# A change to a kernel

A Trainium2 kernel in Tile for eight cores. Each change is traced through the code before it is run; then its result is given, and at the end why.

## The inputs

From the reference program:

~~~python
kernel_name = 'mk_xattn_ffn_d1_seqx_r4_3b9cda'
~~~

The reference program's inputs, by name, type and shape, before any split over the cores:

~~~text
x: bfloat16 [8, 256, 512]
ctx_2048: bfloat16 [8, 256, 512]
mask_Bx1x2048_fk1: bfloat16 [8, 1, 512]
L0_xattn_Wq: bfloat16 [256, 256]
L0_xattn_bq: bfloat16 [256]
L0_xattn_Wk: bfloat16 [256, 256]
L0_xattn_bk: bfloat16 [256]
L0_xattn_Wv: bfloat16 [256, 256]
L0_xattn_bv: bfloat16 [256]
L0_ffn_router_w: bfloat16 [8, 512]
L0_ffn_shared_gate: bfloat16 [352, 512]
L0_ffn_shared_up: bfloat16 [352, 512]
L0_ffn_shared_down: bfloat16 [512, 352]
L0_ffn_w_gate: bfloat16 [8, 352, 512]
L0_ffn_w_up: bfloat16 [8, 352, 512]
L0_ffn_w_down: bfloat16 [8, 512, 352]
~~~

## The kernel

This version passes the check below.

~~~python
from contextlib import ExitStack
import concourse.bass as bass
import concourse.tile as tile
from concourse import mybir
from concourse.kernels.custom_comms.mesh import tile_mesh_allgather_device
AF = mybir.ActivationFunctionType
ALU = mybir.AluOpType
F32 = mybir.dt.float32
BF = mybir.dt.bfloat16
ENG = mybir.EngineType
P = 128
C = 256
T = 512
H = 16
D = 16
E = 8
I = 352
CH = (0, 128, 224)
KC = (P, 96, P)
CAP = 64
def input_shard_spec():
    ax = ("core_a", "core_b", "hbm")
    return {
        "x": (ax, None, None),
        "ctx_2048": (ax, None, None),
        "mask_Bx1x2048_fk1": (ax, None, None),
    }
def kernel(tc, ins, outs):
    nc = tc.nc
    x = ins["x"][0]
    ctx = ins["ctx_2048"][0]
    mask = ins["mask_Bx1x2048_fk1"][0]
    out = outs[0]
    with ExitStack() as st:
        cst = st.enter_context(tc.sbuf_pool(name="cst", bufs=1))
        wp = st.enter_context(tc.sbuf_pool(name="wp", bufs=1))
        act = st.enter_context(tc.sbuf_pool(name="act", bufs=1))
        wk = st.enter_context(tc.sbuf_pool(name="wk", bufs=2))
        pw = st.enter_context(tc.sbuf_pool(name="pw", bufs=3))
        ps_s = st.enter_context(tc.psum_pool(name="ps_s", bufs=5))
        ps_o = st.enter_context(tc.psum_pool(name="ps_o", bufs=1))
        ps_m = st.enter_context(tc.psum_pool(name="ps_m", bufs=2))
        x_sb = act.tile([P, 2, T], BF, name="x_sb")
        c_sb = act.tile([P, 2, T], BF, name="c_sb")
        rows = cst.tile([1, 3 * C + T], BF, name="rows")
        par = cst.tile([1, 2, P], BF, name="par")
        colf = cst.tile([P, 10], F32, name="colf")
        bqp = cst.tile([P, 1], F32, name="bqp")
        ones = cst.tile([P, P], BF, name="ones")
        rw_sb = cst.tile([E, T], BF, name="rw_sb")
        mhalf = cst.tile([P, 2], F32, name="mhalf")
        wT = {n: wp.tile([P, 2, C], BF, name="wT" + n) for n in "kqv"}
        qp = act.tile([P, 4, T], BF, name="qp")
        kp = act.tile([P, 2, T], BF, name="kp")
        va = act.tile([P, 4, H, 32], BF, name="va")
        qin = act.tile([P, 2, T], BF, name="qin")
        xin = act.tile([P, 4, 2, P], BF, name="xin")
        rw9 = cst.tile([P, 4, 9], BF, name="rw9")
        nsrw = cst.tile([P, E], F32, name="nsrw")
        warm = cst.tile([P, T], BF, name="warm")
        bvr = rows[:, 2 * C:3 * C]
        mrow = rows[:, 3 * C:3 * C + T]
        mTf = colf[:, 4:8]
        on2 = act.tile([P, 2, 4, 2, P], BF, name="on2")
        res = act.tile([P, 2, T], F32, name="res")
        osb = act.tile([P, 2, T], BF, name="osb")
        every = [act.tile([P, 8, T], BF, name=f"every{i}") for i in range(2)]
        wg = [wp.tile([P, 4, 2 * I], BF, name=f"wg{p}") for p in range(4)] + [wp.tile([P, 4, I], BF, name="wg4")]
        wu = [wp.tile([P, 4, 2 * I], BF, name=f"wu{p}") for p in range(4)] + [wp.tile([P, 4, I], BF, name="wu4")]
        wd = [wp.tile([P, 3, 2 * T], BF, name=f"wd{p}") for p in range(4)] + [wp.tile([P, 3, T], BF, name="wd4")]
        def load_w(p):
            if p == 4:
                sg, su, sd = ins["L0_ffn_shared_gate"], ins["L0_ffn_shared_up"], ins["L0_ffn_shared_down"]
            else:
                sg, su = (ins[n][2 * p:2 * p + 2].rearrange("e i h -> (e i) h") for n in ("L0_ffn_w_gate", "L0_ffn_w_up"))
                sd = ins["L0_ffn_w_down"][2 * p:2 * p + 2].rearrange("e h i -> (e h) i")
            nc.sync.dma_start_transpose(out=wg[p][:], in_=sg[:, :])
            nc.sync.dma_start_transpose(out=wu[p][:], in_=su[:, :])
            nc.sync.dma_start_transpose(out=wd[p][:, 0:2, :], in_=sd[:, 0:256])
            nc.sync.dma_start_transpose(out=wd[p][:, 2:3, :], in_=sd[:, 224:352])
        st.enter_context(tc.manual_schedule(engines={ENG.PE, ENG.Pool, ENG.SP, ENG.DVE, ENG.Activation}))
        nc.sync.dma_start(out=x_sb[:], in_=x.rearrange("(k p) t -> p k t", p=P))
        nc.scalar.dma_start(out=c_sb[:], in_=ctx.rearrange("(k p) t -> p k t", p=P))
        for n in "kqv":
            nc.sync.dma_start_transpose(out=wT[n][:], in_=ins["L0_xattn_W" + n][:, :])
        nc.scalar.dma_start(out=rw_sb[:], in_=ins["L0_ffn_router_w"][:, :])
        for p in (4, 0, 1, 2, 3):
            load_w(p)
        ident = cst.tile([P, P], BF, name="ident")
        triu = cst.tile([P, P], BF, name="triu")
        iot = cst.tile([P, E, CAP], BF, name="iot")
        nc.vector.memset(warm[:], 0.0)
        nc.vector.memset(ones[:], 1.0)
        nc.vector.memset(mhalf[:], -0.5)
        nc.vector.memset(rw9[:, :, 8:9], 1.0 / T)
        nc.vector.memset(par[:], 0.0)
        nc.vector.memset(va[:], 0.0)
        for q in range(2):
            nc.vector.memset(par[:, q, :].rearrange("p (j q d) -> p j q d", q=2, d=D)[:, :, q, :], 1.0)
        nc.gpsimd.dma_start(out=rows[:, 0:C], in_=ins["L0_xattn_bk"].rearrange("(o c) -> o c", o=1))
        nc.gpsimd.dma_start(out=rows[:, C:2 * C], in_=ins["L0_xattn_bq"].rearrange("(o c) -> o c", o=1))
        nc.gpsimd.dma_start(out=mrow, in_=mask[:, :])
        nc.gpsimd.dma_start(out=bvr, in_=ins["L0_xattn_bv"].rearrange("(o c) -> o c", o=1))
        nc.gpsimd.memset(ident[:], 1.0)
        nc.gpsimd.affine_select(out=ident[:], in_=ident[:], pattern=[[-1, P]], base=0,
                                channel_multiplier=1, compare_op=ALU.is_equal, fill=0.0)
        s6 = wk.tile([P, 2, 6], F32, name="s6a")
        mva = wk.tile([P, 2, 2], F32, name="mva")
        rsa = wk.tile([P, 2], F32, name="rsa")
        for k in range(2):
            nc.vector.bn_stats(out=s6[:, k, :], in_=x_sb[:, k, :])
        for k in range(2):
            nc.vector.bn_aggr(out=mva[:, k, :], in_=s6[:, k, :])
        nc.vector.tensor_scalar(out=rsa[:].unsqueeze(2), in0=mva[:, :, 1:2], scalar1=1e-5, scalar2=None, op0=ALU.add)
        nc.gpsimd.tensor_tensor(out=rsa[:], in0=rsa[:], in1=mhalf[:], op=ALU.pow)
        nc.gpsimd.memset(triu[:], 1.0)
        nc.gpsimd.affine_select(out=triu[:], in_=triu[:], pattern=[[1, P]], base=0,
                                channel_multiplier=-1, compare_op=ALU.is_ge, fill=0.0)
        nc.gpsimd.iota(iot[:], pattern=[[0, E], [1, CAP]], base=1, channel_multiplier=0,
                       allow_small_or_imprecise_dtypes=True)
        PRO, ATT, TAIL = range(3)
        phase = [PRO, 0]
        def mt(shape, dt):
            phase[1] += 1
            if phase[0] == ATT or phase[0] == TAIL and phase[1] % 7 >= 5:
                return ps_m.tile(shape, dt, name="m")
            return ps_s.tile(shape, dt, name="s")
        def evac(dst, src, n):
            if phase[0] == TAIL and n % 2 == 0:
                nc.scalar.copy(out=dst, in_=src)
            else:
                nc.vector.tensor_copy(dst, src)
        def dummy(n, w=T):
            pt = mt([P, T], F32)
            for _ in range(n):
                nc.tensor.matmul(pt[:, 0:w], lhsT=warm[:, 0:P], rhs=warm[:, 0:w], start=True, stop=True)
        def cols():
            pt = mt([P, T], F32)
            srcs = [rows[:, n * P:(n + 1) * P] for n in range(4)] + [mrow[:, n * P:(n + 1) * P] for n in range(4)] + [par[:, q, :] for q in range(2)]
            for n, r in enumerate(srcs):
                nc.tensor.matmul(pt[:, n:n + 1], lhsT=r, rhs=ones[0:1, 0:1], start=True, stop=True)
            nc.vector.tensor_copy(colf[:], pt[:, 0:10])
            nc.vector.tensor_tensor(out=bqp[:], in0=colf[:, 2:3], in1=colf[:, 8:9], op=ALU.mult)
        def xtrans():
            pt = mt([P, 4, 2, P], BF)
            for m in range(2):
                for t4 in range(4):
                    nc.tensor.transpose(pt[:, t4, m, :], x_sb[:, m, t4 * P:(t4 + 1) * P], ident[:])
            nc.scalar.copy(out=xin[:], in_=pt[:])
        def proj(n, src, f):
            pt = mt([P, T], F32)
            for k in range(2):
                nc.tensor.matmul(pt[:], lhsT=wT[n][:, k, f * P:(f + 1) * P], rhs=src[:, k, :], start=(k == 0), stop=(k == 1))
            return pt
        def projk(f):
            pt = proj("k", c_sb, f)
            nc.vector.tensor_scalar(out=kp[:, f, :], in0=pt[:], scalar1=colf[:, f:f + 1], scalar2=None, op0=ALU.add)
        def projq(f):
            pt = proj("q", qin, f)
            for q in range(2):
                if f == 0 and q == 0:
                    nc.scalar.activation(out=qp[:, 0, :], in_=pt[:], func=AF.Identity, scale=colf[:, 8:9], bias=bqp[:])
                else:
                    nc.vector.tensor_scalar(out=qp[:, 2 * f + q, :], in0=pt[:], scalar1=colf[:, 2 + f:3 + f],
                                            scalar2=colf[:, 8 + q:9 + q], op0=ALU.add, op1=ALU.mult)
        def vproj(sc):
            pt = mt([P, T], F32)
            for k in range(2):
                nc.tensor.matmul(pt[:, 0:C], lhsT=c_sb[:, k, sc * P:(sc + 1) * P], rhs=wT["v"][:, k, :],
                                 start=(k == 0), stop=False)
            nc.tensor.matmul(pt[:, 0:C], lhsT=ones[0:1, :], rhs=bvr, start=False, stop=True)
            nc.vector.tensor_scalar(out=va[:, sc, :, 0:16], in0=pt[:, 0:C].rearrange("p (h d) -> p h d", d=D),
                                    scalar1=mTf[:, sc:sc + 1], scalar2=None, op0=ALU.mult)
            nc.vector.tensor_copy(va[:, sc, :, 16:17], mTf[:, sc:sc + 1].unsqueeze(2).to_broadcast([P, H, 1]))
        def rwprep():
            rps = mt([P, 4, E], BF)
            for k in range(4):
                nc.tensor.transpose(rps[:, k, :], rw_sb[:, k * P:(k + 1) * P], ident[0:E, 0:E])
            nc.vector.tensor_copy(rw9[:, :, 0:E], rps[:])
        def rwsum():
            pt = mt([P, T], F32)
            for k in range(4):
                nc.tensor.matmul(pt[:, 0:E], lhsT=ones[:], rhs=rw9[:, k, 0:E], start=(k == 0), stop=(k == 3))
            nc.vector.tensor_scalar(out=nsrw[:], in0=pt[:, 0:E], scalar1=-1.0, scalar2=None, op0=ALU.mult)
        pes, ots = {}, {}
        ahead = []
        def busy(n):
            if not ahead:
                ahead.append(ps_s.tile([P, T], F32, name="s"))
            for _ in range(n):
                nc.tensor.matmul(ahead[0][:], lhsT=warm[:, 0:P], rhs=warm[:], start=True, stop=True)
        def scores(i):
            g, sc = divmod(i, 4)
            pe = pes[i] = pw.tile([P, 4, T], BF, name="pe")
            for j in range(4):
                sps = ahead.pop() if ahead else ps_s.tile([P, T], F32, name="s")
                nc.tensor.matmul(sps[:], lhsT=kp[32 * j:32 * j + 32, g // 2, sc * P:(sc + 1) * P],
                                 rhs=qp[32 * j:32 * j + 32, g, :], start=True, stop=True)
                nc.scalar.activation(out=pe[:, j, :], in_=sps[:], func=AF.Exp, scale=0.25)
        def av(i):
            g, sc = divmod(i, 4)
            f, q = divmod(g, 2)
            if sc == 0:
                ots[g] = ps_o.tile([P, 4, 4, 32], F32, name="o")
            ot, pe = ots[g], pes.pop(i)
            for j in range(4):
                for t4 in range(4):
                    nc.tensor.matmul(ot[:, t4, j, :], lhsT=pe[:, j, t4 * P:(t4 + 1) * P], rhs=va[:, sc, 8 * f + 2 * j + q, :],
                                     start=(sc == 0 and j == 0 and t4 == 0), stop=(sc == 3 and j == 3 and t4 == 3),
                                     skip_group_check=True)
            if sc == 3:
                rc = wk.tile([P, 4, 4, 1], F32, name="rc")
                of = wk.tile([P, 4, 4, D], F32, name="of")
                nc.vector.tensor_scalar(out=rc[:], in0=ot[:, :, :, 16:17], scalar1=1e-37, scalar2=None, op0=ALU.max)
                nc.vector.reciprocal(rc[:], rc[:])
                nc.vector.tensor_tensor(out=rc[:], in0=rc[:], in1=mTf.unsqueeze(2).unsqueeze(3).to_broadcast([P, 4, 4, 1]), op=ALU.mult)
                nc.vector.tensor_tensor(out=of[:], in0=ot[:, :, :, 0:16], in1=rc[:].to_broadcast([P, 4, 4, D]), op=ALU.mult)
                hi, lo = (on2[:, n, :, f, :].rearrange("p k (j q d) -> p k j q d", q=2, d=D)[:, :, :, q, :] for n in range(2))
                nc.vector.tensor_copy(hi, of[:])
                nc.vector.tensor_tensor(out=lo, in0=of[:], in1=hi, op=ALU.subtract)
        def ffn_tile(m):
            lgs = wk.tile([P, 9], F32, name="lgs")
            lgm = wk.tile([P, E], F32, name="lgm")
            mx = wk.tile([P, 8], F32, name="mx")
            nm = wk.tile([P, 1], F32, name="nm")
            msk = wk.tile([P, E], BF, name="msk")
            pr = wk.tile([P, E], F32, name="pr")
            sm = wk.tile([P, 1], F32, name="sm")
            cbh = wk.tile([P, E], BF, name="cbh")
            posm = wk.tile([P, E], BF, name="posm")
            s6 = wk.tile([P, 6], F32, name="s6")
            mv = wk.tile([P, 2], F32, name="mv")
            rs = wk.tile([P, 1], F32, name="rs")
            rs1 = wk.tile([P, 1], F32, name="rs1")
            nmr = wk.tile([P, 1], F32, name="nmr")
            xb = wk.tile([P, T], BF, name="xb")
            xT = wk.tile([P, 4, P], BF, name="xT")
            oh = wk.tile([P, E, CAP], BF, name="oh")
            ohc = wk.tile([P, E, CAP], BF, name="ohc")
            ohT = wk.tile([P, 4, P], BF, name="ohT")
            xg = wk.tile([P, 4, E * CAP], BF, name="xg")
            ths = wk.tile([P, 3, P], F32, name="ths")
            hs = wk.tile([P, 3, P], BF, name="hs")
            ysb = wk.tile([P, 4, T], BF, name="ysb")
            st8 = {}
            def A():
                xa = st8["xa"] = mt([P, T], F32)
                lg = mt([P, T], F32)
                nc.tensor.matmul(xa[:], lhsT=ident[:], rhs=x_sb[:, m, :], start=True, stop=False, skip_group_check=True)
                for n in range(2):
                    for t4 in range(4):
                        nc.tensor.matmul(xa[:, t4 * P:(t4 + 1) * P], lhsT=on2[:, n, t4, m, :], rhs=ident[:], start=False,
                                         stop=(n == 1), skip_group_check=True)
                for n in range(3):
                    for t4 in range(4):
                        lhsT = xin[:, t4, m, :] if n == 0 else on2[:, n - 1, t4, m, :]
                        nc.tensor.matmul(lg[:, 0:9], lhsT=lhsT, rhs=rw9[:, t4, :], start=(n == 0 and t4 == 0), stop=(n == 2 and t4 == 3))
                nc.vector.bn_stats(out=s6[:], in_=xa[:])
                nc.vector.tensor_copy(lgs[:], lg[:, 0:9])
                nc.vector.bn_aggr(out=mv[:], in_=s6[:])
                nc.vector.scalar_tensor_tensor(out=lgm[:], in0=nsrw[:], scalar=lgs[:, 8:9], in1=lgs[:, 0:E], op0=ALU.mult, op1=ALU.add)
                nc.vector.tensor_scalar(out=rs[:], in0=mv[:, 1:2], scalar1=1e-5, scalar2=None, op0=ALU.add)
                nc.gpsimd.tensor_tensor(out=rs[:], in0=rs[:], in1=mhalf[:, 0:1], op=ALU.pow)
                nc.vector.max(out=mx[:], in_=lgm[:])
                nc.vector.tensor_scalar(out=msk[:], in0=lgm[:], scalar1=mx[:, 1:2], scalar2=None, op0=ALU.is_ge)
            def B():
                xa = st8["xa"]
                pp = mt([P, T], F32)
                nc.tensor.matmul(pp[:, 0:E], lhsT=triu[:], rhs=msk[:], start=True, stop=True)
                nc.vector.tensor_tensor(out=posm[:], in0=pp[:, 0:E], in1=msk[:], op=ALU.mult)
                nc.vector.tensor_tensor(out=oh[:], in0=iot[:], in1=posm[:].unsqueeze(2).to_broadcast([P, E, CAP]), op=ALU.is_equal)
                nc.vector.tensor_scalar(out=xb[:], in0=xa[:], scalar1=mv[:, 0:1], scalar2=rs[:], op0=ALU.subtract, op1=ALU.mult)
                nc.vector.tensor_scalar(out=rs1[:], in0=rs[:], scalar1=1.0, scalar2=None, op0=ALU.add)
                nc.vector.scalar_tensor_tensor(out=nmr[:], in0=mv[:, 0:1], scalar=-1.0, in1=rs[:], op0=ALU.mult, op1=ALU.mult)
                nc.vector.scalar_tensor_tensor(out=nm[:], in0=mx[:, 0:1], scalar=-1.0, in1=rs[:], op0=ALU.mult, op1=ALU.mult)
                if m:
                    nc.scalar.activation(out=res[:, m, :], in_=xa[:], func=AF.Identity, scale=rs1[:], bias=nmr[:])
                else:
                    nc.vector.tensor_scalar(out=res[:, m, :], in0=xa[:], scalar1=rs1[:], scalar2=nmr[:], op0=ALU.mult, op1=ALU.add)
            def C():
                xtp = mt([P, 4, P], BF)
                for t4 in range(4):
                    nc.tensor.transpose(xtp[:, t4, :], xb[:, t4 * P:(t4 + 1) * P], ident[:])
                evac(xT[:], xtp[:], 0)
            def G(n):
                for k in (2 * n, 2 * n + 1):
                    gx = mt([P, T], F32)
                    nc.tensor.matmul(gx[:], lhsT=xb[:, k * P:(k + 1) * P], rhs=oh[:].rearrange("p e c -> p (e c)"), start=True, stop=True)
                    evac(xg[:, k, :], gx[:], k + 1)
            def W():
                nc.scalar.activation(out=pr[:], in_=lgm[:], func=AF.Exp, bias=nm[:], scale=rs[:], accum_out=sm[:])
                nc.vector.reciprocal(sm[:], sm[:])
                nc.vector.scalar_tensor_tensor(out=cbh[:], in0=pr[:], scalar=sm[:], in1=msk[:], op0=ALU.mult, op1=ALU.mult)
                nc.vector.tensor_tensor(out=ohc[:], in0=oh[:], in1=cbh[:].unsqueeze(2).to_broadcast([P, E, CAP]), op=ALU.mult)
            def shared(w):
                dst = mt([P, 3, P], F32)
                for j in range(3):
                    for k in range(4):
                        nc.tensor.matmul(dst[:, j, :], lhsT=w[:, k, CH[j]:CH[j] + P], rhs=xT[:, k, :], start=(k == 0), stop=(k == 3))
                return dst
            def S1():
                gs = shared(wg[4])
                nc.scalar.activation(out=ths[:], in_=gs[:], func=AF.Tanh, scale=0.5)
            def S2():
                us = shared(wu[4])
                nc.vector.scalar_tensor_tensor(out=hs[:], in0=ths[:], scalar=1.0, in1=us[:], op0=ALU.add, op1=ALU.mult)
            def ex(e):
                p, h = divmod(e, 2)
                if h == 0:
                    st8[p] = wk.tile([P, 2, 3, CAP], BF, name="he")
                gu = mt([P, 2, 3, CAP], F32)
                for w_i, w in enumerate((wg[p], wu[p])):
                    for j in range(3):
                        for k in range(4):
                            nc.tensor.matmul(gu[:, w_i, j, :], lhsT=w[:, k, h * I + CH[j]:h * I + CH[j] + P],
                                             rhs=xg[:, k, e * CAP:(e + 1) * CAP], start=(k == 0), stop=(k == 3))
                th = wk.tile([P, 3, CAP], F32, name="th")
                nc.scalar.activation(out=th[:], in_=gu[:, 0], func=AF.Tanh, scale=0.5)
                nc.vector.scalar_tensor_tensor(out=st8[p][:, h], in0=th[:], scalar=1.0, in1=gu[:, 1], op0=ALU.add, op1=ALU.mult)
            def O():
                otp = mt([P, 4, P], BF)
                for p4 in range(4):
                    nc.tensor.transpose(otp[:, p4, :], ohc[:, 2 * p4:2 * p4 + 2, :].rearrange("p e c -> p (e c)"), ident[:])
                nc.vector.tensor_copy(ohT[:], otp[:])
            def dn(p):
                yp = mt([P, T], F32)
                for j in range(3):
                    for h in range(2):
                        nc.tensor.matmul(yp[h * 64:h * 64 + 64, :], lhsT=st8[p][0:KC[j], h, j, :],
                                         rhs=wd[p][0:KC[j], j, h * T:(h + 1) * T], start=(j == 0), stop=(j == 2))
                evac(ysb[:, p, :], yp[:], p + 1)
            def Z():
                acc = mt([P, T], F32)
                for p in (0, 1, 2, 4, 3):
                    if p < 4:
                        nc.tensor.matmul(acc[:], lhsT=ohT[:, p, :], rhs=ysb[:, p, :], start=(p == 0), stop=(p == 3))
                        continue
                    for j in range(3):
                        nc.tensor.matmul(acc[:], lhsT=hs[0:KC[j], j, :], rhs=wd[4][0:KC[j], j, :], start=False, stop=False)
                nc.vector.scalar_tensor_tensor(out=osb[:, m, :], in0=acc[:], scalar=0.5, in1=res[:, m, :], op0=ALU.mult, op1=ALU.add)
            table = dict(A=A, B=B, C=C, G0=lambda: G(0), G1=lambda: G(1), W=W, S1=S1, S2=S2, O=O, Z=Z)
            for e in range(E):
                table[f"e{e}"] = lambda e=e: ex(e)
            for p in range(4):
                table[f"d{p}"] = lambda p=p: dn(p)
            return table
        def send(m):
            tile_mesh_allgather_device(tc, every[m][:], osb[:, m, :], "R p f -> S p R f", replica_groups=[list(range(8))])
            nc.sync.dma_start(out=out[:, m * P:(m + 1) * P, :].rearrange("r p f -> p r f"), in_=every[m][:])
        tiles = ffn_tile(0), ffn_tile(1)
        def run(names):
            for name in names.split():
                tiles[int(name[-1])][name[:-2]]()
        dummy(8)
        cols()
        xtrans()
        for k in range(2):
            nc.vector.tensor_scalar(out=qin[:, k, :], in0=x_sb[:, k, :], scalar1=mva[:, k, 0:1], scalar2=rsa[:, k:k + 1],
                                    op0=ALU.subtract, op1=ALU.mult)
        projk(0)
        projq(0)
        scores(0)
        phase[0] = ATT
        vproj(0)
        def w(n):
            return lambda: busy(n)
        def fns(*names):
            return [lambda n=n: run(n) for n in names]
        pre = {0: [lambda: vproj(1)], 1: [lambda: vproj(2)], 2: [lambda: vproj(3)], 3: [w(1), rwsum], 4: [lambda: projk(1)],
               5: [lambda: projq(1)], 6: [w(1)], 7: [w(2)], 9: fns("B.0"), 10: [w(1)], 11: fns("G1.0"), 12: [w(1)],
               13: fns("O.0"), 14: fns("e2.0"), 15: fns("d0.0", "e3.0")}
        post = {0: [w(1)], 1: [w(1)], 2: [rwprep, w(1)], 3: [w(1)], 4: [w(1)], 5: [w(1)], 6: [w(1)], 8: fns("A.0"), 9: [w(2)],
                10: fns("G0.0"), 11: fns("C.0", "W.0"), 12: fns("e0.0"), 13: fns("e1.0")}
        for i in range(16):
            if i < 15:
                scores(i + 1)
            for fn in pre.get(i, ()):
                fn()
            av(i)
            for fn in post.get(i, ()):
                fn()
        phase[0] = TAIL
        run("S1.0 d1.0 A.1 S2.0 e4.0 e5.0 e6.0 B.1 d2.0 e7.0 G0.1 G1.1 C.1 d3.0 W.1 S1.1 e0.1 e1.1 Z.0 O.1 e2.1 d0.1 e3.1 e4.1 d1.1 e5.1 e6.1 d2.1 e7.1 S2.1 d3.1 Z.1")
        send(0)
        send(1)
~~~

## The check

Each version is built for the chip and then run in the instruction-level simulator with its race detector on. The run must end, and the outputs must be finite and agree with the reference within bounds. A version can fail by a data race, a semaphore race, a deadlock, NaN or inf, wrong values, a read of memory that it has not written, or a refusal by the build. The simulator fills memory that was never written with NaN and refuses most reads of bytes that still belong to an earlier tile. Tile gives a tile its slot at its first write; tiles of one tag take their slots in the order in which the code first writes them, while other ready work may be reordered; a deadlock over slots is found when the kernel is built. The race detector takes semaphore waits and drains, with what follows from them, as order. Queue order serves between TensorE's matmuls and transposes, except in the row-tile case below; on another engine it does not order a compute instruction's write after an earlier compute instruction's read, whatever the distance. It also counts as data races, when nothing orders them, two engines on one PSUM bank and 32-partition quadrant, reads included; two matmuls from different row tiles of one tiling mode into one bank and quadrant; and two Pool instructions in which different Q7 cores both read or both write the same 16 partitions, the cores being counted from each operand's start partition. A wait on an engine's compute instruction covers its earlier compute instructions. Most reads of SBUF or PSUM bytes last written under another tensor's name are refused, padding included.

## Change 1, to the kernel above

~~~diff
--- before.py
+++ after.py
@@ -2,7 +2,9 @@
 import concourse.bass as bass
 import concourse.tile as tile
 from concourse import mybir
-from concourse.kernels.custom_comms.mesh import tile_mesh_allgather_device
+from concourse.kernels.custom_comms.operand import get_peer_info
+from concourse.libnrt import PhysicalAddress
+from concourse.replica_groups import logical_to_physical_core_id
 AF = mybir.ActivationFunctionType
 ALU = mybir.AluOpType
 F32 = mybir.dt.float32
@@ -64,7 +66,7 @@
         on2 = act.tile([P, 2, 4, 2, P], BF, name="on2")
         res = act.tile([P, 2, T], F32, name="res")
         osb = act.tile([P, 2, T], BF, name="osb")
-        every = [act.tile([P, 8, T], BF, name=f"every{i}") for i in range(2)]
+        every = [act.tile([P, 7, T], BF, name=f"every{i}") for i in range(2)]
         wg = [wp.tile([P, 4, 2 * I], BF, name=f"wg{p}") for p in range(4)] + [wp.tile([P, 4, I], BF, name="wg4")]
         wu = [wp.tile([P, 4, 2 * I], BF, name=f"wu{p}") for p in range(4)] + [wp.tile([P, 4, I], BF, name="wu4")]
         wd = [wp.tile([P, 3, 2 * T], BF, name=f"wd{p}") for p in range(4)] + [wp.tile([P, 3, T], BF, name="wd4")]
@@ -344,9 +346,20 @@
             for p in range(4):
                 table[f"d{p}"] = lambda p=p: dn(p)
             return table
-        def send(m):
-            tile_mesh_allgather_device(tc, every[m][:], osb[:, m, :], "R p f -> S p R f", replica_groups=[list(range(8))])
-            nc.sync.dma_start(out=out[:, m * P:(m + 1) * P, :].rearrange("r p f -> p r f"), in_=every[m][:])
+        def send(cc, m):
+            for arm in tc.SwitchCoreId([ENG.Pool], n=128):
+                rank = arm.logical % 8
+                chip = [PhysicalAddress.from_phys(logical_to_physical_core_id(arm.logical - rank + r)) for r in range(8)]
+                if rank:
+                    to = get_peer_info(arm.pa, chip[0])
+                    cc.remote_dma(every[m][:, rank - 1, :], osb[:, m, :], remote_sem=cc.sems[m], pid=chip[0].pnc,
+                                  routing_id=chip[0].rid, dma_engine_mask=to.peer_dma_mask)
+                else:
+                    cc.wait_entry_barrier(synchronizes=[])
+                    masks = [get_peer_info(c, arm.pa).peer_dma_mask for c in chip[1:]]
+                    cc.wait_inc(cc.sems[m], sum(k.bit_count() for k in masks), acquire=[every[m][:]])
+            nc.scalar.dma_start(out=out[0, m * P:(m + 1) * P, :], in_=osb[:, m, :])
+            nc.sync.dma_start(out=out[1:8, m * P:(m + 1) * P, :].rearrange("r p f -> p r f"), in_=every[m][:])
         tiles = ffn_tile(0), ffn_tile(1)
         def run(names):
             for name in names.split():
@@ -381,5 +394,6 @@
                 fn()
         phase[0] = TAIL
         run("S1.0 d1.0 A.1 S2.0 e4.0 e5.0 e6.0 B.1 d2.0 e7.0 G0.1 G1.1 C.1 d3.0 W.1 S1.1 e0.1 e1.1 Z.0 O.1 e2.1 d0.1 e3.1 e4.1 d1.1 e5.1 e6.1 d2.1 e7.1 S2.1 d3.1 Z.1")
-        send(0)
-        send(1)
+        with tc.collective(replica_groups=[list(range(8))], shared_outs=[e[:] for e in every], sems=2) as cc:
+            send(cc, 0)
+            send(cc, 1)
~~~

### Trace

1. The diff, in order.
 - Imports: `tile_mesh_allgather_device` goes; `get_peer_info`, `PhysicalAddress` and `logical_to_physical_core_id` come in.
 - `every[i]` shrinks from `[P, 8, T]` to `[P, 7, T]` BF in pool `act`, bufs=1, for two tiles.
 - `send` becomes `send(cc, m)`. It has a Pool switch over core ids with a sending arm (`rank` nonzero) and a receiving arm (`rank` 0), using `cc.sems[m]`.
 - The output store splits: `out[0, ...]` from `osb` on the ACT queue, and `out[1:8, ...]` from `every[m]` on the SP queue.
 - The calls move into `with tc.collective(..., shared_outs=[e[:] for e in every], sems=2) as cc`.

2. Imports and the old call. The only uses of the removed name were in the old `send`, which is replaced. The new names are used only inside the new `send`. No name is left dangling.

3. Size of `every`. A partition held 8 * 512 * 2 = 8192 bytes per tile and now holds 7 * 512 * 2 = 7168. SBUF use falls by 2048 bytes over the two tiles, so space cannot become a refusal. Both tiles have distinct names and bufs=1, so neither inherits a slot from a tile written earlier in this code.

4. Indices of the slots. Sender rank 1 writes `every[m][:, 0, :]`, rank 4 writes index 3, rank 7 writes index 6. The seven indices 0 to 6 are each used once, and all are in bounds. The source `osb[:, m, :]` is [128, 512] BF and the destination slice is [128, 512] BF, so shapes and dtype agree. On rank 0 the store sends index r to `out[r + 1]`, which matches rank - 1. `out[1:8, m*128:(m+1)*128, :]` rearranged is [128, 7, 512], equal to `every[m]`.

5. Is the order of ranks right when there are several chips? `arm.logical - rank + r` gives the eight logical ids of the arm's own group. For logical 0 to 7 this is 0 to 7; for logical 13, rank is 5 and the base is 8. The target is always the group's member 0. The index arithmetic holds.

6. Semaphore counts. A sender passes `dma_engine_mask=to.peer_dma_mask` from `get_peer_info(arm.pa, chip[0])`. The receiver sums `bit_count()` of `get_peer_info(c, arm.pa).peer_dma_mask` for c in `chip[1:]`. The arguments are the same source and destination pairs, so seven masks are summed for seven senders. How many increments each mask bit yields is inside `remote_dma`, which is not printed.
 The Trainium skill's DMA page warns that two DMAs sharing a semaphore can satisfy an intermediate count early. Here the wait is for the whole sum over all senders, so a count below the full total never releases it. `cc.sems[0]` serves m=0 and `cc.sems[1]` serves m=1, so a send for m=1 cannot fill the wait for m=0.

7. Could a sender write too early into rank 0? `every[m]` has no other writer and no earlier reader on rank 0, and its bytes belong to no other tile by step 3. An early remote write would therefore overwrite nothing. Only the receiving arm calls `cc.wait_entry_barrier(synchronizes=[])`; whether `remote_dma` waits for readiness itself lies in lines not shown, so a semaphore fault there cannot be derived.

8. Could Pool wait for ever? Rank 0's Pool issues the barrier and waits for m=0, then for m=1. Senders issue m=0 after `osb[:, 0, :]` is written by `Z.0`, then m=1 after `Z.1`. No printed line makes a sender's `Z` depend on rank 0's data. Pool's last compute work is the `pow` in `A.1`, earlier in the code. The printed waits form no cycle.

9. Sources and neighbours. `osb[:, m, :]` is written by the VectorE `scalar_tensor_tensor` in `Z`, and is then read by Pool's remote DMA and by the ACT-queue store. These two DMA reads of the same SBUF bytes are harmless, and Tile tracks the write before each. The ACT store falls after the last activations in code order, so nothing later on ACT is held by it. DMAs touch SBUF and DRAM only, with no PSUM operand. The `out[0]` and `out[1:8]` ranges do not overlap.

10. Crossbar transposes near remote writes. The debugging page of the Trainium skill needs a cycle of cores or SEngines. The data runs in a star into member 0, and `load_w` transposes are issued at the start on each core. The data writes alone close no cycle.

11. Who writes `every[m]` on ranks 1 to 7? The old allgather had destination `every[m][:]` on every core of the group. In the new code the only target is `pid=chip[0].pnc`. Rank 3, for instance, sends its `osb` to rank 0's index 2; nobody sends to rank 3, and no memset or local copy touches its `every`. The `acquire=[every[m][:]]` sits inside the rank 0 arm.

12. Is the read on those ranks also conditional? The line `nc.sync.dma_start(out=out[1:8, ...], in_=every[m][:])` stands after the `for arm` loop, at the level of `send`, so all eight cores execute it. Listing `every` in `shared_outs` makes the tile known to the collective but shows no store to its bytes. On ranks 1 to 7 the DMA reads 7168 bytes per partition that were never written, for m=0 and again for m=1. The simulator fills these with NaN, and the copy puts NaN in `out[1:8]`. Could it be that only member 0's output is compared? `input_shard_spec` names inputs only, and no printed line limits the outputs to one core.

13. Weighing. Shapes, slots, semaphore totals and order on rank 0 hold. The certain fact is that seven of eight cores store unwritten bytes to their output on every schedule; this reaches the check as NaN, or as a flagged unwritten read. If the comparison took only rank 0, the riskiest access would be the SP read of `every[m]`, closed there by `wait_inc(..., acquire=[every[m][:]])`. On the printed lines the forecast is NaN in the outputs of ranks 1 to 7, with real uncertainty about which cores are judged.

Verdict before the run: it produces NaN or inf (chance of passing: 45 in 100).

### Result

The version read memory that it had not written, or went out of bounds.

~~~text
concourse.bass_interp.WorkerFailure: Worker process crashed during simulation: 2 (exit code 1), 5 (exit code 1), 8 (exit code 1)
Worker 2 raised RuntimeError: Attempt to read data for sbuf tensor every0_141 (id: 29) accessed memory that's uninitialized
(The other workers' errors are in this exception's `raised`, and on stderr.)
~~~

## Trying a fix

Steps 11 and 12 found it: worker 2's line names `every0_141` (id 29), the m=0 tile, read by the unconditional SP store on a core that receives nothing. Workers 5 and 8 also crashed; their own errors are not printed. The store belongs in the receiving arm.

~~~diff
--- before.py
+++ after.py
@@ -359,6 +359,6 @@
                     masks = [get_peer_info(c, arm.pa).peer_dma_mask for c in chip[1:]]
                     cc.wait_inc(cc.sems[m], sum(k.bit_count() for k in masks), acquire=[every[m][:]])
+                    nc.gpsimd.dma_start(out=out[1:8, m * P:(m + 1) * P, :].rearrange("r p f -> p r f"), in_=every[m][:])
             nc.scalar.dma_start(out=out[0, m * P:(m + 1) * P, :], in_=osb[:, m, :])
-            nc.sync.dma_start(out=out[1:8, m * P:(m + 1) * P, :].rearrange("r p f -> p r f"), in_=every[m][:])
         tiles = ffn_tile(0), ffn_tile(1)
         def run(names):
~~~

Both reads of `every[m]` now run only on member 0, on the switch's own engine, Pool, after the arm's announced count. Senders need nothing from that store, so its wait closes no printed cycle. The risks are the mask sums, which the first fault may have hidden, and the outputs: other members leave `out[1:8]` unwritten, which fails if every core's output is compared. Chance of passing: 58 in 100.

The patched version passed the check.

The pass confirms that the faulty read is gone: the patch cures it, since only member 0 reads `every[m]`. It was not run on a chip. The other members leave `out[1:8]` unwritten, so those rows are likely not compared. The store gives up the SP queue, and on member 0 it now holds Pool until the senders' data lands. If other cores' outputs mattered, `out[0]` would need mending too: there it holds the core's own `osb`.

## Why change 1 failed

The rule that decides: a `dma_start` read of SBUF bytes that this core has never written, and that no peer has written for it, is refused. It comes from the message and the stated check. Before the change, `tile_mesh_allgather_device` filled `every` on every core, so the store after it could run on all eight.

Nothing shown here names a check on the chip (not run) that would refuse the read; without one, those cores would store leftover bytes, while rank 0's data is the same by the printed code.

The trace in hindsight. The cause was right and the predicted form was not: the forecast was NaN in the outputs, but the read itself was refused. Steps 11 and 12 decided it.

Step 12 is false in "the copy puts NaN in `out[1:8]`": the copy never happened. Step 8 is false in "Rank 0's Pool issues the barrier and waits for m=0, then for m=1": `wait_inc` here, without `block_collective=True`, executes nothing and itself holds no engine; later accesses to `every[m]` on that core wait. In the patched version Pool does wait, because the store that reads `every[m]` is issued from it.

Steps 6 and 7 rested on unprinted lines of `remote_dma`; the pass of the patched version, which keeps those sends, finds no fault in the simulator. The doubt in step 12 over which cores are compared is likely settled: the check passed with `out[1:8]` unwritten on ranks 1 to 7.

To carry over. When an allgather becomes a gather to one core, check on each other core every read of the receive buffer that stands outside the receiver's arm, and find a write to those bytes, by that core or by a peer sending to it, that is ordered before the read.
